# A change to a kernel

A Trainium2 kernel in Tile for eight cores. Each change is traced through the code before it is run; then its result is given, and at the end why.

## The inputs

From the reference program:

~~~python
kernel_name = 'mk_prb_d1_jaxref_r4_1b7da6'
~~~

The reference program's inputs, by name, type and shape, before any split over the cores:

~~~text
L0_attn_hidden_states: bfloat16 [1, 2048, 1024]
L0_attn_in_proj_w: bfloat16 [10304, 1024]
L0_attn_conv_weight: bfloat16 [6144, 4]
L0_attn_conv_bias: bfloat16 [6144]
L0_attn_dt_bias: bfloat16 [64]
L0_attn_A_log: bfloat16 [64]
L0_attn_D: bfloat16 [64]
L0_attn_norm_weight: bfloat16 [4096]
L0_attn_out_proj_w: bfloat16 [1024, 4096]
L0_ffn_W_base: bfloat16 [1024, 1024]
L0_ffn_b_base: bfloat16 [1024]
L0_ffn_W_router: bfloat16 [8, 1024]
L0_ffn_A: bfloat16 [8, 16, 1024]
L0_ffn_B: bfloat16 [8, 1024, 16]
~~~

## The kernel

This version passes the check below.

~~~python
import concourse.bass as bass
import concourse.tile as tile
from concourse import mybir
from concourse.masks import make_identity
BF = mybir.dt.bfloat16
F32 = mybir.dt.float32
ALU = mybir.AluOpType
ACT = mybir.ActivationFunctionType
ALL = ("core_a", "core_b", "hbm")
RG = [list(range(8))]
L = 2048
DM = 1024
W = 512
NW = L // W
T = W // 8
Q = 128
NQ = W // Q
KT = DM // 128
NT = 6
EPS = 1e-5
PIECES = [(0, 0, 4), (1, 0, 4), (2, 0, 4), (3, 0, 2), (3, 2, 1), (3, 3, 1)]
LOADS = {0: [4], 1: [5], 2: [6, 7], 3: [8], 5: [9], 6: [10, 11], 7: [12, 13], 9: [14], 10: [15]}
EARLY = {6: [10], 8: [12], 10: [15]}
DIFF_AT = {0: [4], 1: [5], 2: [6], 3: [7], 4: [8], 5: [9], 7: [11], 8: [13], 9: [14]}
EXP_AT = {0: [2], 1: [3, 4], 2: [5], 4: [6], 5: [7, 8], 6: [9, 10], 8: [11], 9: [12, 13], 10: [14, 15]}
NSEM = NW + 2 + 2 * len(PIECES)
EXPS, SILU = "natural_log_exp_and_others", "silu_and_others"
def input_shard_spec():
    return {
        "L0_attn_A_log": (ALL,),
        "L0_attn_D": (ALL,),
        "L0_attn_norm_weight": (ALL,),
        "L0_attn_out_proj_w": (None, ALL),
        "L0_ffn_W_base": (ALL, None),
        "L0_ffn_b_base": (ALL,),
        "L0_ffn_B": (None, ALL, None),
    }
def kernel(tc, ins, outs):
    nc = tc.nc
    V, S, P, PE, SP = nc.vector, nc.scalar, nc.gpsimd, nc.tensor, nc.sync
    hs = ins["L0_attn_hidden_states"]
    in_w = ins["L0_attn_in_proj_w"]
    cw, cb = ins["L0_attn_conv_weight"], ins["L0_attn_conv_bias"]
    out = outs[0]
    pid = SP.partition_id()
    from contextlib import ExitStack
    with ExitStack() as es:
        const = es.enter_context(tc.sbuf_pool(name="const", bufs=1))
        keep = es.enter_context(tc.sbuf_pool(name="keep", bufs=1))
        xn = [keep.tile([128, 8, KT, T], BF, name=f"xn{w}") for w in range(NW)]
        recv = [keep.tile([128, 8, NQ, 128], BF, name=f"recv{w}") for w in range(2)]
        g0 = keep.tile([128, 8, KT, T], BF, name="g0")
        hwt_all = keep.tile([128, 8, NW, T], BF, name="hwt_all")
        rdt = keep.tile([128, 8, 2, 8], F32, name="rdt")
        wo = keep.tile([128, 4, DM], BF, name="wo")
        wbt = keep.tile([128, KT + 1, 128], BF, name="wbt")
        resb = keep.tile([128, NW * NQ, 128], BF, name="resb")
        ps = es.enter_context(tc.psum_pool(name="ps", bufs=1))
        def bank(name, tag, dtype=F32, shape=None, bufs=1):
            return ps.tile(shape or [128, 512], dtype, name=name, tag=tag, bufs=bufs)
        ident = const.tile([128, 128], BF, name="ident")
        make_identity(nc, ident[:])
        identf = const.tile([128, 128], F32, name="identf")
        make_identity(nc, identf[:])
        one = const.tile([128, 1], BF, name="one")
        P.memset(one[:], 1.0)
        carry = const.tile([128, NT, 3], BF, name="carry")
        P.memset(carry[:], 0.0)
        onet = const.tile([128, 1], F32, name="onet")
        V.memset(onet[:], 1.0)
        mhalf = const.tile([128, 1], F32, name="mhalf")
        V.memset(mhalf[:], -0.5)
        ET = mybir.EngineType
        es.enter_context(tc.manual_schedule(engines={ET.Activation, ET.Pool, ET.SP}))
        wa = es.enter_context(tc.sbuf_pool(name="wa", bufs=2))
        cc = es.enter_context(tc.collective(
            replica_groups=RG, sems=NSEM,
            shared_outs=[t[:] for t in (*xn, *recv, g0, hwt_all, rdt)]))
        free_sems = list(cc.sems)
        def exchange(out, in_, **pattern):
            sem = free_sems.pop(0)
            inc = cc.remote_dma_broadcast_einops(out, in_, remote_sem=sem, **pattern)
            cc.wait_inc(sem, inc, acquire=[out])
        sstack = ExitStack()
        st = sstack.enter_context(tc.sbuf_pool(name="st", bufs=1))
        ident2 = st.tile([128, 2, 2, 128], F32, name="ident2")
        tri2 = st.tile([128, 2, 2, 128], F32, name="tri2")
        def build(t, sgns):
            P.memset(t[:], 0.0)
            for b in range(2):
                P.memset(t[64 * b:64 * b + 64, b], 1.0)
                for r in range(2):
                    blk = t[64 * b:64 * b + 64, b, r, :]
                    for sgn in sgns:
                        P.affine_select(out=blk, in_=blk, compare_op=ALU.is_ge, fill=0.0,
                                        base=-sgn * 64 * r, pattern=[[sgn, 128]], channel_multiplier=-sgn)
        build(tri2, (1,))
        xr = []
        for q in range(2):
            t = st.tile([128, DM], BF, name=f"xr{q}")
            SP.dma_start(out=t[:],
                         in_=hs[0].rearrange("(w r) c -> w r c", r=W)[2 * q:2 * q + 2, bass.ds(pid * T, T), :])
            xr.append(t)
        dtr_raw = st.tile([72, DM], BF, name="dtr_raw")
        S.dma_start(out=dtr_raw[0:64, :], in_=in_w[10240:10304, :])
        S.dma_start(out=dtr_raw[64:72, :], in_=ins["L0_ffn_W_router"][:, :])
        dtb = const.tile([128, 64], BF, name="dtb")
        S.dma_start(out=dtb[:], in_=ins["L0_attn_dt_bias"][:].partition_broadcast(128))
        alog = const.tile([128, 8], BF, name="alog")
        S.dma_start(out=alog[:], in_=ins["L0_attn_A_log"][:].partition_broadcast(128))
        a_raw = st.tile([128, DM], BF, name="a_raw")
        S.dma_start(out=a_raw[:], in_=ins["L0_ffn_A"][:, :, :].rearrange("e r d -> (e r) d"))
        raw = {}
        def load_rows(c, base):
            t = st.tile([128, DM], BF, name=f"raw{c}", tag="raw", bufs=6)
            SP.dma_start(out=t[:], in_=in_w[bass.ds(base, 128), :])
            raw[c] = t
        row_base = {c: pid * 512 + (4096 + c * 128) for c in range(4)}
        row_base[4] = pid * 128 + 8192
        row_base[5] = pid * 128 + 9216
        for c in range(4):
            row_base[6 + c] = pid * 512 + c * 128
        order = (4, 5, 0, 1, 2, 3)
        for c in order:
            load_rows(c, row_base[c])
        cwb = const.tile([128, NT, 4], BF, name="cwb")
        cbb = const.tile([128, NT], BF, name="cbb")
        SP.dma_start(out=cwb[:, 0:4, :], in_=cw[bass.ds(pid * 512, 512), :].rearrange("(a p) k -> p a k", p=128))
        SP.dma_start(out=cwb[:, 4, :], in_=cw[bass.ds(pid * 128 + 4096, 128), :])
        SP.dma_start(out=cwb[:, 5, :], in_=cw[bass.ds(pid * 128 + 5120, 128), :])
        SP.dma_start(out=cbb[:, 0:4], in_=cb[bass.ds(pid * 512, 512)].rearrange("(a p) -> p a", p=128))
        SP.dma_start(out=cbb[:, 4:5], in_=cb[bass.ds(pid * 128 + 4096, 128)].rearrange("(a p) -> p a", p=128))
        SP.dma_start(out=cbb[:, 5:6], in_=cb[bass.ds(pid * 128 + 5120, 128)].rearrange("(a p) -> p a", p=128))
        nwb = const.tile([128, 4], BF, name="nwb")
        SP.dma_start(out=nwb[:], in_=ins["L0_attn_norm_weight"][:].rearrange("(a p) -> p a", p=128))
        dsb = const.tile([128, 4], BF, name="dsb")
        for h in range(2):
            SP.dma_start(out=dsb[64 * h:64 * h + 64, :],
                         in_=ins["L0_attn_D"][:].rearrange("(j two) -> two j", two=2)[h, :].partition_broadcast(64))
        for c in (6, 7, 8, 9):
            load_rows(c, row_base[c])
        wo_raw = st.tile([128, KT, 512], BF, name="wo_raw")
        for h in range(2):
            SP.dma_start(out=wo_raw[:, 4 * h:4 * h + 4, :],
                         in_=ins["L0_attn_out_proj_w"][512 * h:512 * h + 512, :].rearrange("(a p) i -> p a i", p=128))
        wb_raw = st.tile([128, DM], BF, name="wb_raw", tag="raw", bufs=6)
        SP.dma_start(out=wb_raw[:], in_=ins["L0_ffn_W_base"][:, :])
        bm_raw = st.tile([128, 8, 16], BF, name="bm_raw")
        SP.dma_start(out=bm_raw[:], in_=ins["L0_ffn_B"][:, :, :].rearrange("e o r -> o e r"))
        bias = const.tile([128, 128], BF, name="bias")
        SP.dma_start(out=bias[:], in_=ins["L0_ffn_b_base"][:].partition_broadcast(128))
        startup = es.enter_context(ExitStack())
        startup.enter_context(tc.manual_schedule(engines={ET.PE, ET.DVE}))
        S.preload_act_table_set(EXPS)
        def evac(dst, src, on_act):
            if on_act:
                S.activation(dst, src, ACT.Copy)
            else:
                V.tensor_copy(out=dst, in_=src)
        def transpose_rows(src_of, n, name, tag):
            tp = bank(name, tag, BF, [128, KT, 128], bufs=2 if tag in ("acc", "out") else 1)
            for k in range(KT):
                PE.transpose(tp[:, k, :n], src_of(k), ident[:n, :n])
            return tp
        win = {}
        def make_win(c, tag, on_act):
            tp = transpose_rows(lambda k: raw[c][:, 128 * k:128 * k + 128], 128, "tpw", tag)
            win[c] = keep.tile([128, KT, 128], BF, name=f"win{c}")
            evac(win[c][:], tp[:], on_act)
        def norm_stats(q, halves):
            if 0 in halves:
                norm[q] = [st.tile([128, 2, 6], F32, name="stats", bufs=2)]
            stats = norm[q][0]
            for j in halves:
                V.bn_stats(stats[:, j, :], xr[q][:, 512 * j:512 * j + 512])
            if 1 in halves:
                mv = st.tile([128, 2], F32, name="mv", bufs=2)
                V.bn_aggr(mv[:], stats[:].rearrange("p a b -> p (a b)"))
                rs = st.tile([128, 1], F32, name="rs", bufs=2)
                V.tensor_scalar(out=rs[:], in0=mv[:, 1:2], scalar1=EPS, scalar2=None, op0=ALU.add)
                P.tensor_tensor(out=rs[:], in0=rs[:], in1=mhalf[:], op=ALU.pow)
                norm[q] += [mv, rs]
        def norm_apply(q, tag):
            _, mv, rs = norm[q]
            xq = xr[q]
            V.tensor_scalar(out=xq[:], in0=xq[:], scalar1=mv[:, 0:1], scalar2=rs[:], op0=ALU.subtract, op1=ALU.mult)
            tp = bank("tpx", tag, BF, [128, KT, 2, T])
            for k in range(KT):
                PE.transpose(tp[:, k, :, :].rearrange("p a b -> p (a b)"), xq[:, 128 * k:128 * k + 128], ident[:])
            return tp
        def norm_out(q, tp):
            m = mine[q] = st.tile([128, 2, KT, T], BF, name=f"mine{q}")
            V.tensor_copy(out=m[:, 0], in_=tp[:, :, 0, :])
            S.activation(m[:, 1], tp[:, :, 1, :], ACT.Copy)
        def gather_xn(w):
            exchange(xn[w][:], mine[w // 2][:, w % 2], repeat="R p k f -> S p R k f")
        def project_mine(q):
            hp = bank("hp", "out", F32, [128, 200], bufs=2)
            for k in range(KT):
                for j in range(2):
                    PE.matmul(hp[64 * j:64 * j + 64, :], mine[q][:, j, k, :], art[:, k, :],
                              start=(k == 0), stop=(k == KT - 1))
            return hp
        def step_sizes(q):
            z = st.tile([128, 64], F32, name="z", bufs=2)
            V.tensor_tensor(out=z[:], in0=hps[q][:, 128:192], in1=dtbf[:], op=ALU.add)
            e = st.tile([128, 64], F32, name="ze", bufs=2)
            V.tensor_scalar(out=e[:], in0=z[:], scalar1=-1.0, scalar2=None, op0=ALU.mult)
            V.tensor_tensor(out=e[:], in0=e[:], in1=z[:], op=ALU.min)
            S.activation(e[:], e[:], ACT.Exp)
            S.activation(e[:], e[:], ACT.Ln, bias=onet[:])
            return z, e
        def step_out(q, z, e):
            V.scalar_tensor_tensor(out=sdt[:, :, q, :], in0=z[:].rearrange("p (s h) -> p s h", s=8), scalar=0.0,
                                   in1=e[:].rearrange("p (s h) -> p s h", s=8), op0=ALU.max, op1=ALU.add)
        def router_exp(q):
            hp = hps[q]
            lg = st.tile([128, 8], F32, name="lg", bufs=2)
            V.tensor_copy(out=lg[:], in_=hp[:, 192:200])
            m8 = st.tile([128, 8], F32, name="m8", bufs=2)
            V.max(out=m8[:], in_=lg[:])
            nm = st.tile([128, 1], F32, name="nm", bufs=2)
            V.tensor_scalar(out=nm[:], in0=m8[:, 0:1], scalar1=-1.0, scalar2=None, op0=ALU.mult)
            ex = st.tile([128, 9], F32, name="ex", bufs=2)
            S.activation(ex[:, 0:8], lg[:], ACT.Exp, bias=nm[:])
            S.activation(ex[:, 8:9], m8[:, 1:2], ACT.Exp, bias=nm[:])
            return lg, m8, ex
        def router_weights(q, lg, m8, ex):
            den = st.tile([128, 1], F32, name="den", bufs=2)
            V.tensor_scalar(out=den[:], in0=ex[:, 8:9], scalar1=1.0, scalar2=0.5, op0=ALU.add, op1=ALU.mult)
            V.reciprocal(den[:], den[:])
            wt = st.tile([128, 8], F32, name="wt", bufs=2)
            V.scalar_tensor_tensor(out=wt[:], in0=lg[:], scalar=m8[:, 1:2], in1=ex[:, 0:8], op0=ALU.is_ge, op1=ALU.mult)
            V.tensor_scalar(out=wt[:], in0=wt[:], scalar1=den[:], scalar2=None, op0=ALU.mult)
            hw = st.tile([128, 8, 16], BF, name="hw", bufs=2)
            V.tensor_tensor(out=hw[:], in0=hps[q][:, 0:128].rearrange("p (e r) -> p e r", e=8),
                            in1=wt[:].unsqueeze(2).to_broadcast([128, 8, 16]), op=ALU.mult)
            return hw
        def router_out(q, hw):
            tp = bank("tph", "tr", BF, [128, 128])
            PE.transpose(tp[:], hw[:].rearrange("p e r -> p (e r)"), ident[:])
            V.tensor_copy(out=hwt[:, 2 * q:2 * q + 2, :].rearrange("p a b -> p (a b)"), in_=tp[:])
        def whole(src, mat, name):
            pt = bank(name, "misc", F32, [128, 2, NQ, 16])
            view = src[:].rearrange("p (j r) q h -> p r j (q h)", r=2)
            for b in range(2):
                for r in range(2):
                    PE.matmul(pt[:, b], mat[:, b, r, :], view[:, r], start=(r == 0), stop=(r == 1))
            return pt
        def heads(t, w, j):
            return t[:, w % 2, j, 8 * (w // 2):8 * (w // 2) + 8]
        art = st.tile([128, KT, 200], BF, name="art")
        sdt = st.tile([128, 8, 2, 8], F32, name="sdt")
        hwt = st.tile([128, NW, T], BF, name="hwt")
        da = const.tile([128, 8, 2, 8], F32, name="da")
        dtc = const.tile([128, 2, NQ, 16], F32, name="dtc")
        cum = const.tile([128, 2, NQ, 16], F32, name="cum")
        cts = st.tile([128, 128], F32, name="cts")
        dram = es.enter_context(tc.tile_pool(name="dram", bufs=1, space=bass.MemoryType.DRAM))
        dr = dram.tile([128, 128], F32, name="dr")
        norm, mine, hps = {}, {}, {}
        conv_out, gates = {}, {}
        cums, es_eb, es_E, es_end = {}, {}, {}, {}
        chunks = [(w, j) for w in range(NW) for j in range(NQ)]
        def proj(w, c):
            acc = bank("acc", "acc", bufs=2)
            for k in range(KT):
                PE.matmul(acc[:], win[c][:, k, :], xn[w][:, :, k, :], start=(k == 0), stop=(k == KT - 1))
            return acc
        def unit(w, c):
            conv(w, c, *conv_in(w, c, proj(w, c)))
        def conv_in(w, c, acc):
            if w not in conv_out:
                conv_out[w] = wa.tile([128, NT, W], BF, name="cv")
            h = wa.tile([128, 3 + W], BF, name="h")
            S.activation(h[:, 3:], acc[:], ACT.Copy)
            pr = wa.tile([128, 4, W], BF, name="pr")
            S.activation(pr[:, 3, :], acc[:], ACT.Identity, scale=cwf[:, c, 3:4])
            if w == 0:
                S.activation(pr[:, 2, 1:W], acc[:, 0:W - 1], ACT.Identity, scale=cwf[:, c, 2:3])
                P.memset(pr[:, 2, 0:1], 0.0)
                P.memset(h[:, 0:3], 0.0)
                P.tensor_copy(out=carry[:, c, :], in_=h[:, W:W + 3])
            return h, pr
        def conv(w, c, h, pr):
            if w:
                V.tensor_copy(out=h[:, 0:3], in_=carry[:, c, :])
                if w + 1 < NW:
                    V.tensor_copy(out=carry[:, c, :], in_=h[:, W:W + 3])
            for k in range(3 if w else 2):
                V.tensor_scalar(out=pr[:, k, :], in0=h[:, k:k + W], scalar1=cwf[:, c, k:k + 1], scalar2=None,
                                op0=ALU.mult)
            V.tensor_tensor(out=pr[:, 0:2, :], in0=pr[:, 0:2, :], in1=pr[:, 2:4, :], op=ALU.add)
            V.tensor_tensor(out=conv_out[w][:, c, :], in0=pr[:, 0, :], in1=pr[:, 1, :], op=ALU.add)
        def silu(w, c):
            t = conv_out[w]
            S.activation(t[:, c, :], t[:, c, :], ACT.Silu, bias=cbf[:, c:c + 1])
        def gate(w, c):
            if w not in gates:
                gates[w] = wa.tile([128, 4, W], BF, name="sg")
            acc = proj(w, 6 + c)
            S.activation(gates[w][:, c, :], acc[:], ACT.Silu)
        def decay_load(n):
            if n >= len(chunks):
                return
            w, j = chunks[n]
            row = (w % 2) * 64 + j * 16 + (w // 2) * 8
            cumb = wa.tile([128, 8, Q], F32, name="cumb", bufs=3)
            SP.dma_start(out=cumb[:], in_=dr[row:row + 8, :].partition_broadcast(128))
            cums[n] = [cumb, None]
        def decay_diff(n):
            if n >= len(chunks):
                return
            cumb = cums[n][0]
            cumd = cums[n][1] = wa.tile([128, 8, Q], F32, name="cumd", bufs=2)
            P.tensor_tensor(out=cumd[:], in0=cumb[:],
                            in1=heads(cum, *chunks[n]).unsqueeze(2).to_broadcast([128, 8, Q]), op=ALU.subtract)
            P.affine_select(out=cumd[:], in_=cumd[:], compare_op=ALU.is_ge, fill=-1.0e30, base=0,
                            pattern=[[0, 8], [1, Q]], channel_multiplier=-1)
        def decay_exp(n):
            if n >= len(chunks):
                return
            cumb, cumd = cums.pop(n)
            pool, bufs = (wa, 2) if n % 6 < 2 else (wb2, 4)
            eb = pool.tile([128, 8, Q], BF, name="eb", bufs=bufs)
            S.activation(eb[:], cumb[:], ACT.Exp)
            E = pool.tile([128, 8, Q], BF, name="E", bufs=bufs)
            S.activation(E[:], cumd[:], ACT.Exp)
            es_eb[chunks[n]], es_E[chunks[n]] = eb, E
        def residual(w):
            rw = resb[:, NQ * w:NQ * w + NQ, :]
            P.tensor_tensor(out=rw, in0=rw, in1=bias[:].unsqueeze(1).to_broadcast([128, NQ, 128]), op=ALU.add)
        def ffn(w):
            fp = bank("fp", "out", F32, [128, NQ, 128], bufs=2)
            for t in range(NQ):
                for k in range(KT + 1):
                    for r in range(2):
                        lhs = xn[w][:, 2 * t + r, k, :] if k < KT else hwt_all[:, 2 * t + r, w, :]
                        PE.matmul(fp[64 * r:64 * r + 64, t, :], lhs, wbt[:, k, :], start=(k == 0), stop=(k == KT))
            rw = resb[:, NQ * w:NQ * w + NQ, :]
            with tc.issue_after(state["ygi"].ins):
                V.tensor_tensor(out=rw, in0=fp[:], in1=rw, op=ALU.add)
        state, ready, sends = {}, {}, {}
        sent, done, stores = [], [], []
        piece_of = {(w, j): (n, w, j0, nj) for n, (w, j0, nj) in enumerate(PIECES) for j in range(j0, j0 + nj)}
        def prep(w, j):
            cv = conv_out[w]
            sl = slice(j * Q, j * Q + Q)
            eb, E = es_eb[w, j], es_E[w, j]
            dx = wb2.tile([128, 4, Q], BF, name="dx", bufs=3)
            ends = es_end[w, j] = wa.tile([128, 2, 8], BF, name="ends", bufs=6)
            V.tensor_copy(out=ends[:, 0, :], in_=eb[:, :, Q - 1])
            V.tensor_copy(out=ends[:, 1, :], in_=E[:, :, Q - 1])
            tp = bank("tps", "tr", BF, [128, 5, 128])
            for c in range(5):
                PE.transpose(tp[:, c, :], cv[:, c, sl], ident[:])
            xdt = wb2.tile([128, 8, 64], BF, name="xdt", bufs=3)
            V.tensor_tensor(out=xdt[:], in0=tp[:, 0:4, :].rearrange("p a (b c) -> p (a b) c", b=2),
                            in1=heads(dtc, w, j).unsqueeze(2).to_broadcast([128, 8, 64]), op=ALU.mult)
            bt = wb2.tile([128, 128], BF, name="bt", bufs=3)
            S.activation(bt[:], tp[:, 4, :], ACT.Copy)
            cbp = bank("cbp", "misc", F32, [128, 128])
            PE.matmul(cbp[:], cv[:, 4, sl], cv[:, 5, sl], start=True, stop=True)
            cbs = wb2.tile([128, 128], BF, name="cbs")
            S.activation(cbs[:], cbp[:], ACT.Copy)
            M = E
            V.tensor_tensor(out=M[:], in0=E[:], in1=cbs[:].unsqueeze(1).to_broadcast([128, 8, Q]), op=ALU.mult)
            first = (w == 0 and j == 0)
            last = (w == NW - 1 and j == NQ - 1)
            ce = xw = None
            if not first:
                ce = eb
                V.tensor_tensor(out=ce[:], in0=eb[:], in1=cv[:, 5, sl].unsqueeze(1).to_broadcast([128, 8, Q]),
                                op=ALU.mult)
            if not last:
                xw = wb2.tile([128, 8, 64], BF, name="xw", bufs=3)
                P.tensor_tensor(out=xw[:], in0=xdt[:], in1=es_end[w, j][:, 1, :].unsqueeze(2).to_broadcast([128, 8, 64]), op=ALU.mult)
            P.tensor_tensor(out=dx[:], in0=cv[:, 0:4, sl], in1=dsb[:].unsqueeze(2).to_broadcast([128, 4, Q]), op=ALU.mult)
            ready[w, j] = (eb, dx, xdt, bt, M, ce, xw)
        def main_y(w, j):
            eb, dx, xdt, bt, M, ce, xw = ready[w, j]
            first = ce is None
            yp = bank("yp", "Y", F32, [128, 4, Q])
            for p4 in range(4):
                for hh in range(2):
                    h = 2 * p4 + hh
                    PE.matmul(yp[64 * hh:64 * hh + 64, p4, :], xdt[:, h, :], M[:, h, :], start=True, stop=first)
                if not first:
                    for hh in range(2):
                        h = 2 * p4 + hh
                        PE.matmul(yp[64 * hh:64 * hh + 64, p4, :], state["bf"][:, h, :], ce[:, h, :],
                                  start=False, stop=True)
            y = wb2.tile([128, 4, Q], BF, name="y")
            V.tensor_tensor(out=y[:], in0=yp[:], in1=dx[:], op=ALU.add)
            yg = wb2.tile([128, 4, Q], BF, name="yg")
            state["ygi"] = V.tensor_tensor(out=yg[:], in0=y[:], in1=gates[w][:, :, j * Q:j * Q + Q], op=ALU.mult)
            state[w, j] = (y, yg)
        def main_s(w, j):
            eb, dx, xdt, bt, M, ce, xw = ready.pop((w, j))
            if xw is None:
                return
            sp = bank("sp", "S", F32, [128, 8, 64])
            PE.matmul(sp[:].rearrange("p a b -> p (a b)"), bt[:], xw[:].rearrange("p a b -> p (a b)"),
                      start=True, stop=True)
            sn = wb2.tile([128, 8, 64], F32, name="sn", bufs=1)
            if ce is None:
                V.tensor_copy(out=sn[:], in_=sp[:])
            else:
                V.tensor_tensor(out=sn[:], in0=state["dec"][:], in1=sp[:], op=ALU.add)
            sb = state["bf"] = wb2.tile([128, 8, 64], BF, name="sb")
            V.tensor_copy(out=sb[:], in_=sn[:])
            n = NQ * w + j + 1
            if n + 1 < len(chunks):
                dec = state["dec"] = wb2.tile([128, 8, 64], F32, name="dec", bufs=1)
                P.tensor_tensor(out=dec[:], in0=sn[:],
                                in1=es_end[chunks[n]][:, 0, :].unsqueeze(2).to_broadcast([128, 8, 64]), op=ALU.mult)
        def variance(w, j):
            y = state[w, j][0]
            ysq = wb2.tile([128, 4, Q], BF, name="ysq", bufs=1)
            S.activation(ysq[:], y[:], ACT.Square)
            vp = bank("vp", "misc", F32, [128, 1])
            for i in range(4):
                PE.matmul(vp[:], ysq[:, i, :], one[:], start=(i == 0), stop=(i == 3))
            rs = wb2.tile([128, 1], F32, name="rsd")
            V.tensor_scalar(out=rs[:], in0=vp[:], scalar1=1.0 / 512.0, scalar2=EPS, op0=ALU.mult, op1=ALU.add)
            P.tensor_tensor(out=rs[:], in0=rs[:], in1=mhalf[:], op=ALU.pow)
            state["rs", w, j] = rs
        def post(w, j):
            n, _, j0, nj = piece_of[w, j]
            y, yg = state.pop((w, j))
            rs = state.pop(("rs", w, j))
            if j == j0:
                sends[n] = wb2.tile([128, 8, nj, 128], BF, name="send", tag="send", bufs=1,
                                    padded_shape=[128, 8, NQ, 128])
            send = sends[n]
            for h in range(2):
                op = bank("op", "out", F32, [128, 4, 128], bufs=2)
                for i in range(4):
                    PE.matmul(op[:].rearrange("p a b -> p (a b)"), yg[:, i, :], wo[:, i, 512 * h:512 * h + 512],
                              start=(i == 0), stop=(i == 3))
                dst = send[:, 4 * h:4 * h + 4, j - j0, :]
                if h == 0:
                    V.tensor_scalar(out=dst, in0=op[:], scalar1=rs[:], scalar2=None, op0=ALU.mult)
                else:
                    S.activation(dst, op[:], ACT.Identity, scale=rs[:])
            if j == j0 + nj - 1:
                r = recv[w % 2][:, :, j0:j0 + nj, :]
                sent.append((r, send))
        def send_partials():
            if sent:
                r, send = sent.pop(0)
                exchange(r, send[:], rearrange="R p S t c -> S p R t c")
        def final(n):
            w, j0, nj = PIECES[n]
            rw = resb[:, NQ * w + j0:NQ * w + j0 + nj, :]
            rv = recv[w % 2][:, :, j0:j0 + nj, :]
            o = wb2.tile([128, nj, 128], BF, name="o", tag="o", bufs=1, padded_shape=[128, NQ, 128])
            if w + 1 < NW - 1:
                with tc.issue_after(state["ygi"].ins):
                    for m in (4, 2, 1):
                        V.tensor_tensor(out=rv[:, 0:m], in0=rv[:, 0:m], in1=rv[:, m:2 * m], op=ALU.add)
                    V.tensor_tensor(out=o[:], in0=rv[:, 0], in1=rw, op=ALU.add)
            else:
                fp = bank("fo", "out", F32, [128, nj, 128], bufs=2)
                for r in range(8):
                    PE.matmul(fp[:].rearrange("p a b -> p (a b)"), ident[:], rv[:, r].rearrange("p a b -> p (a b)"),
                              start=(r == 0), stop=(r == 7))
                V.tensor_tensor(out=o[:], in0=fp[:], in1=rw, op=ALU.add)
            buf = xn[w - 1] if w else g0
            g = buf[:].rearrange("p r k t -> p (r k t)")[:, 1024 * j0:1024 * (j0 + nj)].rearrange(
                "p (t r c) -> p t r c", r=8, t=nj)
            done.append((g, o, w, j0, nj))
        def send_output():
            if done:
                g, o, *where = done.pop(0)
                exchange(g, o[:], repeat="R p t c -> S p t R c")
                stores.append((g, *where))
        def store():
            if not stores:
                return
            g, w, j0, nj = stores.pop(0)
            t0 = w * W + j0 * 128
            SP.dma_start(out=out[0, t0:t0 + nj * 128, :].rearrange("(t p) c -> p t c", p=128),
                         in_=g.rearrange("p t r c -> p t (r c)"))
        def run_exps(n):
            for i in EXP_AT.get(n, ()):
                decay_exp(i)
        def run_diffs(n):
            for i in DIFF_AT.get(n, ()):
                decay_diff(i)
        av = const.tile([128, 8], F32, name="av")
        S.activation(av[:], alog[:], ACT.Exp)
        tp = transpose_rows(lambda k: dtr_raw[:, 128 * k:128 * k + 128], 72, "tpd", "Y")
        evac(art[:, :, 128:200], tp[:, :, 0:72], True)
        tp = transpose_rows(lambda k: a_raw[:, 128 * k:128 * k + 128], 128, "tpa", "S")
        evac(art[:, :, 0:128], tp[:], True)
        norm_stats(0, (0, 1))
        norm_stats(1, (0,))
        tp0 = norm_apply(0, "tr")
        norm_stats(1, (1,))
        make_win(4, "acc", True)
        norm_out(0, tp0)
        gather_xn(0)
        build(ident2, (1, -1))
        tp1 = norm_apply(1, "misc")
        dtbf = const.tile([128, 64], F32, name="dtbf")
        V.tensor_copy(out=dtbf[:], in_=dtb[:])
        make_win(5, "acc", False)
        norm_out(1, tp1)
        make_win(0, "Y", False)
        hps[0] = project_mine(0)
        hps[1] = project_mine(1)
        z0 = step_sizes(0)
        z1 = step_sizes(1)
        make_win(1, "S", True)
        step_out(0, *z0)
        step_out(1, *z1)
        exchange(rdt[:], sdt[:], rearrange="R p S q h -> S p R q h")
        gather_xn(1)
        acc4 = proj(0, 4)
        make_win(2, "Y", False)
        r0 = router_exp(0)
        r1 = router_exp(1)
        make_win(3, "S", False)
        cwf = const.tile([128, NT, 4], F32, name="cwf")
        V.tensor_copy(out=cwf[:], in_=cwb[:])
        cbf = const.tile([128, NT], F32, name="cbf")
        V.tensor_copy(out=cbf[:], in_=cbb[:])
        in4 = conv_in(0, 4, acc4)
        in5 = conv_in(0, 5, proj(0, 5))
        V.tensor_scalar(out=av[:], in0=av[:], scalar1=-1.0, scalar2=None, op0=ALU.mult)
        V.tensor_tensor(out=da[:], in0=rdt[:], in1=av[:].unsqueeze(1).unsqueeze(1).to_broadcast([128, 8, 2, 8]),
                        op=ALU.mult)
        pt = whole(da, tri2, "cp")
        V.tensor_copy(out=cum[:], in_=pt[:])
        hw0 = router_weights(0, *r0)
        ct = bank("ct", "misc", F32, [128, 128])
        PE.transpose(ct[:], cum[:].rearrange("p a b c -> p (a b c)"), identf[:])
        V.tensor_copy(out=cts[:], in_=ct[:])
        in0 = conv_in(0, 0, proj(0, 0))
        conv(0, 4, *in4)
        hw1 = router_weights(1, *r1)
        SP.dma_start(out=dr[:], in_=cts[:])
        decay_load(0)
        decay_load(1)
        conv(0, 5, *in5)
        in1 = conv_in(0, 1, proj(0, 1))
        decay_diff(0)
        router_out(0, hw0)
        router_out(1, hw1)
        exchange(hwt_all[:], hwt[:], repeat="R p w f -> S p R w f")
        conv(0, 0, *in0)
        in2 = conv_in(0, 2, proj(0, 2))
        decay_diff(1)
        pt = whole(rdt, ident2, "dtp")
        make_win(6, "Y", False)
        decay_exp(0)
        conv(0, 1, *in1)
        V.tensor_copy(out=dtc[:], in_=pt[:])
        in3 = conv_in(0, 3, proj(0, 3))
        conv(0, 2, *in2)
        decay_load(2)
        decay_exp(1)
        SP.dma_start(out=resb[:], in_=hs[0, :, bass.ds(pid * 128, 128)].rearrange("(a p) c -> p a c", p=128))
        make_win(7, "S", False)
        nw = const.tile([128, 4], F32, name="nw")
        V.tensor_copy(out=nw[:], in_=nwb[:])
        wot = {}
        def wo_rows(i):
            wot[i] = transpose_rows(lambda k: wo_raw[:, k, 128 * i:128 * i + 128], 128, "tpo", "out")
        def wo_out(i):
            V.tensor_scalar(out=wo[:, i, :], in0=wot.pop(i)[:].rearrange("p k a -> p (k a)"), scalar1=nw[:, i:i + 1],
                            scalar2=None, op0=ALU.mult)
        conv(0, 3, *in3)
        wo_rows(0)
        wo_rows(1)
        S.preload_act_table_set(SILU)
        make_win(8, "Y", False)
        silu(0, 4)
        silu(0, 5)
        silu(0, 0)
        silu(0, 1)
        make_win(9, "S", False)
        wo_out(0)
        wo_out(1)
        gate(0, 0)
        silu(0, 2)
        wo_rows(2)
        wo_out(2)
        wo_rows(3)
        wo_out(3)
        silu(0, 3)
        gate(0, 1)
        gather_xn(2)
        gather_xn(3)
        tp = transpose_rows(lambda k: wb_raw[:, 128 * k:128 * k + 128], 128, "tpb", "out")
        V.tensor_copy(out=wbt[:, 0:KT, :], in_=tp[:])
        tp = bank("tpm", "out", BF, [128, 128], bufs=2)
        PE.transpose(tp[:], bm_raw[:].rearrange("p e r -> p (e r)"), ident[:])
        V.tensor_copy(out=wbt[:, KT, :], in_=tp[:])
        sstack.close()
        wb2 = es.enter_context(tc.sbuf_pool(name="wb2", bufs=2, reuse_waits="tile"))
        decay_load(3)
        decay_diff(2)
        prep(0, 0)
        gate(0, 2)
        prep(0, 1)
        gate(0, 3)
        decay_diff(3)
        startup.close()
        for w in range(NW):
            more = w + 1 < NW
            for j in range(NQ):
                n = NQ * w + j
                for i in LOADS.get(n, ()):
                    decay_load(i)
                store()
                for i in EARLY.get(n, ()):
                    decay_diff(i)
                main_y(w, j)
                if n:
                    variance(*chunks[n - 1])
                if j == 0:
                    if more:
                        S.preload_act_table_set(EXPS)
                        run_exps(n)
                    if more:
                        unit(w + 1, 4)
                    main_s(w, 0)
                    if w:
                        post(w - 1, NQ - 1)
                    if more:
                        unit(w + 1, 5)
                    if w == 0 or not more:
                        ffn(w)
                    send_partials()
                    run_diffs(n)
                elif j == 1:
                    run_exps(n)
                    if more:
                        unit(w + 1, 0)
                    prep(w, 2)
                    main_s(w, 1)
                    post(w, 0)
                    if more:
                        unit(w + 1, 1)
                        residual(w)
                    else:
                        final(w - 1)
                        send_output()
                    run_diffs(n)
                elif j == 2:
                    if more:
                        unit(w + 1, 2)
                    prep(w, 3)
                    main_s(w, 2)
                    post(w, 1)
                    run_exps(n)
                    if more:
                        unit(w + 1, 3)
                    else:
                        send_partials()
                    if w + 2 < NW:
                        ffn(w + 1)
                    run_diffs(n)
                else:
                    S.preload_act_table_set(SILU)
                    if more:
                        silu(w + 1, 4)
                        silu(w + 1, 5)
                        gate(w + 1, 0)
                        silu(w + 1, 0)
                        silu(w + 1, 1)
                        gate(w + 1, 1)
                        silu(w + 1, 2)
                        silu(w + 1, 3)
                    post(w, 2)
                    if w == NW - 2:
                        residual(w + 1)
                    run_diffs(n)
                    if more:
                        gate(w + 1, 2)
                        prep(w + 1, 0)
                        gate(w + 1, 3)
                    main_s(w, 3)
                    if more:
                        prep(w + 1, 1)
                        if w:
                            final(w - 1)
                            send_output()
        variance(NW - 1, NQ - 1)
        send_partials()
        post(NW - 1, NQ - 1)
        final(3)
        send_partials()
        send_output()
        store()
        for n in (4, 5):
            final(n)
            send_output()
            store()
~~~

## The check

Each version is built for the chip and then run in the instruction-level simulator with its race detector on. The run must end, and the outputs must be finite and agree with the reference within bounds. A version can fail by a data race, a semaphore race, a deadlock, NaN or inf, wrong values, a read of memory that it has not written, or a refusal by the build. The simulator fills memory that was never written with NaN and refuses most reads of bytes that still belong to an earlier tile. Tile gives a tile its slot at its first write; tiles of one tag take their slots in the order in which the code first writes them, while other ready work may be reordered; a deadlock over slots is found when the kernel is built. The race detector takes semaphore waits and drains, with what follows from them, as order. Queue order serves between TensorE's matmuls and transposes, except in the row-tile case below; on another engine it does not order a compute instruction's write after an earlier compute instruction's read, whatever the distance. It also counts as data races, when nothing orders them, two engines on one PSUM bank and 32-partition quadrant, reads included; two matmuls from different row tiles of one tiling mode into one bank and quadrant; and two Pool instructions in which different Q7 cores both read or both write the same 16 partitions, the cores being counted from each operand's start partition. A wait on an engine's compute instruction covers its earlier compute instructions. Most reads of SBUF or PSUM bytes last written under another tensor's name are refused, padding included.

## Change 1, to the kernel above

~~~diff
--- before.py
+++ after.py
@@ -430,8 +430,11 @@
             y, yg = state.pop((w, j))
             rs = state.pop(("rs", w, j))
             if j == j0:
-                sends[n] = wb2.tile([128, 8, nj, 128], BF, name="send", tag="send", bufs=1,
-                                    padded_shape=[128, 8, NQ, 128])
+                if w + 1 < NW:
+                    sends[n] = wb2.tile([128, 8, nj, 128], BF, name="send", tag="send", bufs=1)[:]
+                else:
+                    sends[n] = g0[:].rearrange("p r k t -> p (r k t)")[:, 1024 * j0:1024 * (j0 + nj)].rearrange(
+                        "p (s t c) -> p s t c", s=8, t=nj)
             send = sends[n]
             for h in range(2):
                 op = bank("op", "out", F32, [128, 4, 128], bufs=2)
@@ -449,12 +452,12 @@
         def send_partials():
             if sent:
                 r, send = sent.pop(0)
-                exchange(r, send[:], rearrange="R p S t c -> S p R t c")
+                exchange(r, send, rearrange="R p S t c -> S p R t c")
         def final(n):
             w, j0, nj = PIECES[n]
             rw = resb[:, NQ * w + j0:NQ * w + j0 + nj, :]
             rv = recv[w % 2][:, :, j0:j0 + nj, :]
-            o = wb2.tile([128, nj, 128], BF, name="o", tag="o", bufs=1, padded_shape=[128, NQ, 128])
+            o = wb2.tile([128, nj, 128], BF, name="o", tag="o", bufs=2, padded_shape=[128, NQ, 128])
             if w + 1 < NW - 1:
                 with tc.issue_after(state["ygi"].ins):
                     for m in (4, 2, 1):
@@ -608,8 +611,7 @@
         gate(0, 3)
         decay_diff(3)
         startup.close()
-        for w in range(NW):
-            more = w + 1 < NW
+        for w in range(NW - 1):
             for j in range(NQ):
                 n = NQ * w + j
                 for i in LOADS.get(n, ()):
@@ -621,81 +623,102 @@
                 if n:
                     variance(*chunks[n - 1])
                 if j == 0:
-                    if more:
-                        S.preload_act_table_set(EXPS)
-                        run_exps(n)
-                    if more:
-                        unit(w + 1, 4)
+                    S.preload_act_table_set(EXPS)
+                    run_exps(n)
+                    unit(w + 1, 4)
                     main_s(w, 0)
                     if w:
                         post(w - 1, NQ - 1)
-                    if more:
-                        unit(w + 1, 5)
-                    if w == 0 or not more:
+                    unit(w + 1, 5)
+                    if w == 0:
                         ffn(w)
+                    run_diffs(n)
                     send_partials()
-                    run_diffs(n)
                 elif j == 1:
                     run_exps(n)
-                    if more:
-                        unit(w + 1, 0)
+                    unit(w + 1, 0)
                     prep(w, 2)
                     main_s(w, 1)
                     post(w, 0)
-                    if more:
-                        unit(w + 1, 1)
-                        residual(w)
-                    else:
-                        final(w - 1)
-                        send_output()
+                    unit(w + 1, 1)
+                    residual(w)
                     run_diffs(n)
                 elif j == 2:
-                    if more:
-                        unit(w + 1, 2)
+                    unit(w + 1, 2)
                     prep(w, 3)
                     main_s(w, 2)
                     post(w, 1)
                     run_exps(n)
-                    if more:
-                        unit(w + 1, 3)
-                    else:
-                        send_partials()
+                    unit(w + 1, 3)
                     if w + 2 < NW:
                         ffn(w + 1)
                     run_diffs(n)
                 else:
                     S.preload_act_table_set(SILU)
-                    if more:
-                        silu(w + 1, 4)
-                        silu(w + 1, 5)
+                    if w == NW - 2:
+                        for c in (4, 5, 0, 1, 2, 3):
+                            silu(w + 1, c)
+                        post(w, 2)
+                        residual(w + 1)
+                        prep(w + 1, 0)
+                        main_s(w, 3)
                         gate(w + 1, 0)
-                        silu(w + 1, 0)
-                        silu(w + 1, 1)
+                        prep(w + 1, 1)
                         gate(w + 1, 1)
-                        silu(w + 1, 2)
-                        silu(w + 1, 3)
+                        final(w - 1)
+                        send_output()
+                        continue
+                    silu(w + 1, 4)
+                    silu(w + 1, 5)
+                    gate(w + 1, 0)
+                    silu(w + 1, 0)
+                    silu(w + 1, 1)
+                    gate(w + 1, 1)
+                    silu(w + 1, 2)
+                    silu(w + 1, 3)
                     post(w, 2)
-                    if w == NW - 2:
-                        residual(w + 1)
                     run_diffs(n)
-                    if more:
-                        gate(w + 1, 2)
-                        prep(w + 1, 0)
-                        gate(w + 1, 3)
+                    gate(w + 1, 2)
+                    prep(w + 1, 0)
+                    gate(w + 1, 3)
                     main_s(w, 3)
-                    if more:
-                        prep(w + 1, 1)
-                        if w:
-                            final(w - 1)
-                            send_output()
-        variance(NW - 1, NQ - 1)
+                    prep(w + 1, 1)
+                    if w:
+                        final(w - 1)
+                        send_output()
+        w = NW - 1
+        store()
+        main_y(w, 0)
+        variance(w - 1, NQ - 1)
+        gate(w, 2)
+        main_s(w, 0)
+        gate(w, 3)
+        prep(w, 2)
+        post(w - 1, NQ - 1)
         send_partials()
-        post(NW - 1, NQ - 1)
-        final(3)
+        store()
+        main_y(w, 1)
+        variance(w, 0)
+        main_s(w, 1)
+        prep(w, 3)
+        post(w, 0)
+        main_y(w, 2)
+        variance(w, 1)
+        main_s(w, 2)
+        post(w, 1)
         send_partials()
+        main_y(w, 3)
+        variance(w, 2)
+        variance(w, 3)
+        post(w, 2)
+        send_partials()
+        final(2)
         send_output()
+        post(w, 3)
+        send_partials()
+        ffn(w)
         store()
-        for n in (4, 5):
+        for n in (3, 4, 5):
             final(n)
             send_output()
             store()
~~~

### Trace

1. The diff, in order:
   - `post`: the `send` source is a `wb2` tile (tag `send`, bufs 1, nj=4) for w<3. For w=3 it is a view of `g0`, columns 1024*j0 to 1024*(j0+nj).
   - `send_partials`: passes `send` instead of `send[:]`.
   - `final`: tag `o` goes from bufs 1 to 2.
   - Loop: `range(NW - 1)`, with the `more` tests removed. At j=0 `run_diffs` moves ahead of `send_partials`.
   - j=3, w=2: a new branch with six `silu`, `post`, `residual`, `prep(3,0)`, `main_s(2,3)`, `gate(3,0)`, `prep(3,1)`, `gate(3,1)`, `final(1)`, `send_output`, `continue`.
   - Tail: window 3 is written out by hand, with `gate(w, 2)`, `gate(w, 3)`, the posts, sends, finals and stores reordered.

2. `send` in `g0`. `g0` holds 8*8*64 = 4096 bf16 per partition.
   - Piece 3 (j0=0, nj=2) takes 0:2048, piece 4 takes 2048:3072, piece 5 takes 3072:4096. `"p (s t c) -> p s t c"` with s=8 gives 8*nj*128 = 1024*nj, so the shapes agree.
   - `dst = send[:, 4 * h:4 * h + 4, j - j0, :]` uses j-j0 = 0,1 then 0 then 0, in range. Both halves (h=0 on V, h=1 on S) are written before the exchange reads them.
   - Does an earlier use of `g0` collide? `buf = xn[w - 1] if w else g0` is used by `final(0)` at n=7. That output is acquired, and then stored by `store()` at n=8, before `post(3,0)` writes. The read and the write are of one tile, so the dependency is tracked, and no other exchange targets `g0`.

3. Slots of `send`. Only windows 0 to 2 allocate it, each with nj=4, so 8192 bytes as before. Dropping the padding changes nothing.

4. Space. `o` grows by 1024 bytes.
   - keep: 97024 (xn 32768, recv 16384, g0 8192, hwt_all 4096, rdt 512, wo 8192, wbt 2304, resb 4096, win 20480).
   - const: about 3488.
   - wa: 59648 (cv 12288, h 2112, pr 8192, sg 8192, cumb 12288, cumd 8192, eb and E 8192, ends 192).
   - wb2: 48448 (eb and E 16384, dx 3072, xdt 3072, bt 768, cbs 512, xw 3072, y and yg 4096, sn 2048, sb 2048, dec 2048, ysq 1024, rsd 64, send 8192, o 2048).
   - The sum is 208608. The Trainium skill's SBUF page leaves about 208 KiB usable, so about 4,200 bytes remain.

5. `run_diffs` before `send_partials` at j=0. n=0 runs diff 4, n=4 diff 8, n=8 diff 13. Diff 8 takes the `cumd` slot of 6, and `EXP_AT[4]=[6]` is written earlier in that trip. Diff 13 takes the slot of 11, and exp 11 runs at n=8. No diff depends on the exchange, so no cycle arises.

6. Dropped helper calls for n=11 to 15. `DIFF_AT`, `EXP_AT`, `LOADS` and `EARLY` have no key above 10. All 16 exps are done by n=10, so nothing is lost.

7. Exchange counts. Partials are sent for pieces 0 (n=4), 1 (n=8), 2, 3, 4, 5: six. Outputs are also six, with four gathers and two others: 18 = `NSEM`. Stores cover piece 0 at n=8, piece 1 at the tail's first `store()`, piece 2 after `ffn(w)`, and 3, 4, 5 in the last loop.

8. Gates, the moved block. `gates[w] = wa.tile([128, 4, W], BF, name="sg")` is one tile with four channels, and `gate(w, c)` writes only `gates[w][:, c, :]`. The pool has bufs=2, so gates[3] takes the slot of gates[1].
   - For windows 1 and 2, `gate(w + 1, 0..3)` all run at j=3, before the next window's `main_y(w, 0)`.
   - For window 3 the n=11 branch runs `gate(w + 1, 0)` and `gate(w + 1, 1)`, then `continue`. Channels 2 and 3 are unwritten at that point.
   - The tail then runs `store()`, `main_y(w, 0)`, `variance(w - 1, NQ - 1)` and only then `gate(w, 2)`; `gate(w, 3)` follows `main_s(w, 0)`.
   - Does `main_y(3, 0)` need them? Its body is unchanged: `V.tensor_tensor(out=yg[:], in0=y[:], in1=gates[w][:, :, j * Q:j * Q + Q], op=ALU.mult)`. The second index is a full slice, so all four channels, columns 0:128, are read.

9. Could a scheduler move the gates ahead? Dependencies follow program order: the read comes first, so the later `S.activation(gates[w][:, 2, :], ...)` is a write after that read and must wait for it. Hence on every schedule the V read meets channels 2 and 3 of columns 0:128 without a write under gates[3]. Those bytes were last written by `gate(1, 2)` and `gate(1, 3)` as gates[1]. The read is of another tile's leftovers, and the check refuses it.

10. Remaining tail.
    - `y`/`yg` (bufs 2): (2,3) and (3,0) are held together, with `post(2,3)` before `main_y(3,1)`. (3,2) and (3,3) are held together after `post(3,1)`. It fits.
    - `rsd` (bufs 2): (3,2) and (3,3) are live together, (3,1) already posted.
    - `dx`, `xdt`, `xw` (bufs 3): `prep(3,2)` reuses the slot of (2,3), freed by `main_y(2,3)` for `dx` and `xdt` and by `main_s(2,3)` for `xw`; `prep(3,3)` comes after `main_s(3,1)`.
    - `es_end`: `main_s(2,3)` reads (3,0), `main_s(3,0)` reads (3,1) and `main_s(3,1)` reads (3,2), each after its prep.
    - `o` has two slots. `final(2)` and `final(3)` target xn[1] and xn[2], whose projections and ffn precede, while `ffn(3)` reads xn[3]. No build deadlock shows.

11. Weighing. The space, slot, semaphore-count and `g0` questions close. One certain fault remains: `main_y(3, 0)` reads channels 2 and 3 of the gate tile before `gate(w, 2)` and `gate(w, 3)` write them, in bytes still holding gates[1]. Nothing found earlier in the build or run stops the kernel, so the forecast is a refused read of stale memory at the first chunk of window 3.

Verdict before the run: it reads memory that it has not written, or goes out of bounds (chance of passing: 3 in 100).

### Result

The version read memory that it had not written, or went out of bounds.

~~~text
concourse.bass_interp.WorkerFailure: Worker process crashed during simulation: 1 (exit code 1), 2 (exit code 1), 3 (exit code 1), 4 (exit code 1), 5 (exit code 1), 6 (exit code 1), 8 (exit code 1)
Worker 1 raised RuntimeError: Attempt to read data for sbuf tensor sg_2530 (id: 381) accessed memory that's potentially conflicting with
- sg_1367 (line 300, id: 201)
(The other workers' errors are in this exception's `raised`, and on stderr.)
~~~

## Trying a fix

Steps 8 and 9 found this: sg_2530 (id 381) is gates[3], and sg_1367 (id 201, line 300) is likely gates[1], the slot's previous tile. One repair is to place `gate(w, 2)` and `gate(w, 3)` before the tail's `main_y(w, 0)`.

~~~diff
--- before.py
+++ after.py
@@ -689,9 +689,9 @@
         w = NW - 1
         store()
+        gate(w, 2)
+        gate(w, 3)
         main_y(w, 0)
         variance(w - 1, NQ - 1)
-        gate(w, 2)
         main_s(w, 0)
-        gate(w, 3)
         prep(w, 2)
         post(w - 1, NQ - 1)
~~~

All four channels of gates[3] are then written before the first full-slice read. The two projections use the two `acc` banks in turn, and their inputs xn[3] and win are ready, so no slot cycle arises; no tile is added, so the space total stays. What remains is a fault that the first hid in the tail, chiefly in `g0` as a send source or in exchange order. The recount of slots, posts and stores finds none. Chance of passing: 85 in 100.

The patched version failed with a data race.

~~~text
concourse.bass_interp.WorkerRaceCondition: Worker process crashed during simulation: 1 (exit code 1), 2 (exit code 1), 3 (exit code 1), 4 (exit code 1), 5 (exit code 1), 6 (exit code 1), 7 (exit code 1), 8 (exit code 1)
Worker 1 raised bass_rust.RaceCondition: Multi-core race on recv1_107: prior op issued by core 0, current op issued by core 4 (detected on core 0)
WRITE(recv1_107) without proper synchronization with prior op READ(recv1_107) which is core 0 DVE instruction #342, but this WRITE is only synchronized with core 0 DVE instructions through #295.
Prior Instruction I-2575 : DVE TensorTensor wait:S[collective_8_88]>=16 out=[dt.bfloat16@recv1_107_set:[[4096, 128], [1, 2048]]] in=[dt.bfloat16@recv1_107_set:[[4096, 128], [1, 2048]], dt.bfloat16@recv1_107_set+2048:[[4096, 128], [1, 2048]]] op=AluOpType.add  update:S[DVE_88]++1 layer=timed_kernel
[cut]
~~~

### A second try, on top of the first

The stale gate read is gone; a fault that it hid now shows. I-2575, core 0's DVE #342, reads recv1_107 at 0 and +2048: `final(1)`'s first add, for m=4. The current op is cut; core 4's write is likely piece 3's push. By default `cc.wait_inc` holds no engine; here it is a use of received data that orders the later send. Every core's piece 2 push follows its output 1 send, which waits for `final(1)`. Before the change, `final(2)` used all piece 2 pushes, and its output left before piece 3. The change put `final(2)` behind the pushes of pieces 3 and 4, leaving order only through #295. Putting `final(2)` and `send_output()` before piece 3's `send_partials()` restores that chain and covers pieces 4 and 5 too.

~~~diff
--- before.py
+++ after.py
@@ -707,4 +707,6 @@
         main_s(w, 2)
         post(w, 1)
+        final(2)
+        send_output()
         send_partials()
         main_y(w, 3)
@@ -713,6 +715,4 @@
         post(w, 2)
         send_partials()
-        final(2)
-        send_output()
         post(w, 3)
         send_partials()
~~~

Piece 3's push then follows output 2's send, whose source waits for the sum over all eight piece 2 partials, so every core's `final(1)` precedes any write into recv1. The count stays 18 exchanges, in one order on all cores, and `o` keeps its two slots. Piece 2 is sent before `final(2)` needs it, so no cross-core cycle arises. What remains is a later race on xn[1], xn[2] or `g0`; their earlier readers appear ordered by the same chain. Chance of passing: 86 in 100.

The patched version passed the check.

The pass confirms that both faults are gone and that no further one shows in the check; the patched version was not run on a chip. The patch cures both, and gives up gates 2 and 3 behind `main_y(w, 0)` and the late `final(2)`. Those gates could also stand before `continue`. The forecast's "precedes any write into recv1" is false: piece 1's own pushes come before `final(1)`; it holds for the pushes of pieces 3 to 5.

## Why change 1 failed

The first fault falls under the check's own rule: most reads of bytes that still belong to an earlier tile are refused. Tile keeps dependent accesses in program order, so a gate written after the read cannot serve it. In the kernel above, `gate(w + 1, 2)` and `gate(w + 1, 3)` at j=3 preceded the next window's `main_y`.

The second falls under another rule: by default `cc.wait_inc` only declares a count, and this core's later reads and writes of the acquired buffer wait for it. In this kernel, without `block_collective=True`, a peer's push into a reused buffer is therefore ordered after that buffer's last reader only if the push itself waits, directly or through other instructions, for something sent after that read. The tail's first `store()` does use output 1, but no push waits for it. The kernel above supplied this with `final(2)` and its `send_output()` at n=13, ahead of piece 3's push at n=14. The writing instruction is left out of the message; that it was piece 3's push is inferred from the code.

A chip would be harmed by the first fault: by the code, chunk (3,0) would be gated by window 1's values in two of four channels (not run).

The trace in hindsight. The forecast was right. Steps 8 and 9 decided it. Recounting gives the same figures: 208608 bytes with about 4,200 spare, 18 semaphores, and no key above 10. The trace missed a second fault. Step 7 counts the exchanges and step 10 follows local slots, but neither asks what orders a peer's piece 3 push after `final(1)`, so "One certain fault remains" in step 11 left one uncounted. The pass of the patched version bears out that the tiles fit, that no slot deadlock shows, and that `g0` can serve as the source of window 3's sends.

To carry over. When a change moves some writes of a multi-channel tile past a consumer, check that each channel the consumer's slice covers is written, under that tile's name, earlier in program order. When it moves a use of received data past a send, check that the send is still ordered after every peer's last read of the buffer it overwrites.
